# A change to a kernel

A Trainium2 kernel in raw Bass. Each change is traced through the code before it is run; then its result is given, and at the end why.

## The inputs

From the reference program:

~~~python
kernel_name = 'mk_conv_seq_d2_conv_nchw384_r4_2826e3'
~~~

The reference program's inputs, by name, type and shape:

~~~text
x: float32 [16, 96, 56, 56]
L0_conv_dw_w: float32 [96, 1, 7, 7]
L0_conv_dw_b: float32 [96]
L0_conv_ln_w: float32 [96]
L0_conv_ln_b: float32 [96]
L0_conv_w1: float32 [96, 384]
L0_conv_b1: float32 [384]
L0_conv_grn_gamma: float32 [384]
L0_conv_grn_beta: float32 [384]
L0_conv_w2: float32 [384, 96]
L0_conv_b2: float32 [96]
L1_conv_weight: float32 [96, 1, 3, 3]
L1_conv_bias: float32 [96]
~~~

## The kernel

This version passes the check below. Parts that the changes do not touch are left out, as marked.

~~~python
from contextlib import ExitStack
import numpy as np
import concourse.bass as bass
from concourse import mybir
ALU = mybir.AluOpType
ACT = mybir.ActivationFunctionType
AX = mybir.AxisListType
F32 = mybir.dt.float32
F32R = mybir.dt.float32r
BF16 = mybir.dt.bfloat16
I32 = mybir.dt.int32
U32 = mybir.dt.uint32
NIMG, C, H, W = 16, 96, 56, 56
HID = 4 * C
HW = H * W
PAIR = 2 * W
NPAIR = H // 2
JP = NPAIR + 1
CB = 4
# ... lines 20 to 29 stand in the diff
NBODY = NBATCH // 2
HALO = 2
SLOTS = NPAIR + 2 * HALO
NPIX = NIMG * NPAIR
NCOL = NIMG * JP
LSTEP = 64
TW = 2 * LSTEP
LPAD = LSTEP
CH = 448
NCH = HW // CH
MT = HID // 128
# ... lines 41 to 47 left out
SQ_SPLIT = 4
SQ_WIDE = SQ_SPLIT * CH
Z_USES = ((NCH + 1) // 2, NCH // 2)
LEAD = 2
FIRST_LEAD = 3
def need(eng, sem, value):
    if isinstance(value, int) and value <= 0:
        return
    eng.wait_ge(sem, value)
def forwards(v, n):
    (part, (bank, _), (step, _)) = v.ap
    return bass.AP(tensor=v.tensor, offset=v.offset + W - 1,
                   ap=[part, [W, n], [bank, 2], [-1, W]])
def z_slot(p, t):
    return 2 * p + t % 2
def build(nc, x, dw_w, dw_b, ln_w, ln_b, w1, b1, grn_gamma, grn_beta, w2, b2, cw, cb, out):
    y_dram = nc.dram_tensor("y_scratch", (NIMG, C, H, W), F32)
    z_dram = nc.dram_tensor("z_scratch", (NIMG, C, H, W), F32)
    st_dram = nc.dram_tensor("stats_scratch", (NIMG, HW), F32)
    KA, KC = 4, 2
    lines_a = nc.dram_tensor("lines_a", (LPAD + C * TW * KA + TW + LPAD,), F32)
    lines_c = nc.dram_tensor("lines_c", (LPAD + C * TW * KC + TW + LPAD,), BF16)
    with ExitStack() as ctx:
        def sb(name, shape, dt=F32):
            return ctx.enter_context(nc.sbuf_tensor(name, shape, dt))
        def sem(name):
            return ctx.enter_context(nc.semaphore(name))
        ident = sb("ident", [128, 128])
# ... lines 76 to 104 left out
        class Carve:
            def __init__(self, region, limit):
                self.region, self.limit, self.at = region, limit, 0
            def __call__(self, parts, *dims):
                size = int(np.prod(dims))
                v = self.region[0:parts, self.at:self.at + size]
                self.at += size
                assert self.at <= self.limit, self.at
                if len(dims) > 1:
                    names = "abcdef"[:len(dims)]
                    v = v.rearrange(f"p ({' '.join(names)}) -> p {' '.join(names)}",
# ... lines 116 to 129 stand in the diff
        rstd = conv(TW, NPIX)
        var = conv(TW, NPIX)
        root = conv(TW, NPIX)
        rstd_in = conv(TW, NPIX)
        res1 = conv(IG * NPAIR, G * PAIR)
        wa = conv(C, 49)
        wc = conv(C, 9)
        wc1 = conv(C, 9)
        wc2 = conv(C, 9)
        wc3 = conv(C, 9)
        la = conv(C, KA * TW)
        lc = conv(C, KC * TW)
        w1r = conv(C, HID)
        w1g = conv(C, HID)
        lcb = conv(C, KC * TW // 2).bitcast(BF16)
        zrow = conv(1, TW + LPAD)
        bq = [conv(TW, C) for _ in range(3)]
        toep_b = toep[:, 0, 0:2].rearrange("p c n -> p (c n)").bitcast(BF16).rearrange("p (s c n) -> p s c n", s=2, c=CB)
# ... lines 148 to 160 left out
        BANK = 512
        psum = ctx.enter_context(nc.psum_tensor("psum", [128, 8, BANK], F32))
        bank = [psum[:, i, :] for i in range(8)]
        p_conv, p_in = bank[2:4], psum[:, 0:2, :]
        p_back = {"a": [psum[:, 4:6, :]], "c": [psum[:, 4:6, :], psum[:, 6:8, :]]}
        mean = bank[6][:, 0:NPIX]
# ... lines 167 to 175 left out
        t_first = [sem(f"t_first{k}") for k in range(CB)]
        consts = sem("consts")
        prep = sem("prep")
        dve_chain = sem("dve_chain")
        halo = sem("halo")
        lines_made = sem("lines_made")
        lines_out = sem("lines_out")
# ... lines 183 to 194 stand in the diff
        stat_t = sem("stat_t")
        stat_rows = sem("stat_rows")
        stat_out = sem("stat_out")
        y_in = [sem("y_in0"), sem("y_in1")]
        x_in = [sem(f"x_in{t}") for t in range(NCH)]
        r_in = [sem("r_in0"), sem("r_in1")]
        r_first = sem("r_first")
        t_in = [[sem(f"t_in{p}_{t}") for t in range(NCH)] for p in range(2)]
# ... lines 203 to 213 left out
        grn_step = sem("grn_step")
        w2_ready = sem("w2_ready")
        o_done = sem("o_done")
        v_ready = sem("v_ready")
        r_ready = sem("r_ready")
# ... lines 219 to 238 stand in the diff
            if S is stages["a"]:
                need(eng, S["yt"], CB * b + s + 1)
            elif s == CB - 1:
                need(eng, S["ytd"], b + 1)
            else:
                need(eng, S["yt"], (CB - 1) * b + s + 1)
        def bodies(eng, body, peeled=1):
            for it in range(peeled):
                body(it, it == 0, False)
            with eng.Fori(peeled, NBODY - 1) as it:
                body(it, False, False)
            body(NBODY - 1, False, True)
        def steps(eng, step):
            step(0, 0)
            step(1, 1)
            step(2, 0)
            with eng.Fori(1, (NIMG - 2) // 2) as q:
                step(2 * q + 1, 1)
                step(2 * q + 2, 0)
            step(NIMG - 1, 1)
            step(NIMG, 0)
        x_v = x.rearrange("b c h w -> b c (h w)")
        y_v = y_dram.ap().rearrange("b c h w -> b c (h w)")
        z_v = z_dram.ap().rearrange("b c h w -> b c (h w)")
        out_v = out.rearrange("b c h w -> b c (h w)")
        NSMALL = 8
        def by_vector(i, m, part):
            return isinstance(i, int) and (i == 0 and (part == 0 or m == 0) or i == NIMG - 1 and part == 1 and m == 0)
        V_FIRST, V_LAST = MT + 1, 1
        def act_squares(i, m, part):
            if isinstance(i, int) and i == 0:
# ... lines 270 to 291 stand in the diff
                sp.dma_start(lines.ap()[0:LPAD].rearrange("(o n) -> o n", o=1), zrow[:, 0:LPAD]).then_inc(lines_out, 16)
# ... lines 293 to 339 stand in the diff
                sp.wait_ge(stages["a"][f"st{s}"], 64 * NBODY)
            sp.wait_ge(lines_out, 6 * 16)
            def load_y(i, p):
                sp.dma_start(yraw[:, p, :], y_v[i]).then_inc(y_in[p], 16)
            def load_next(i, p, t):
                need(sp, scale_done, NCH * (i - 2) + t + 1)
                cols = slice(CH * t, CH * t + CH)
                sp.dma_start(yraw[:, p, cols], y_v[i][:, cols]).then_inc(t_in[p][t], 16)
                sp.dma_start(rb[:, p, cols], st_dram.ap().rearrange("(i o) t -> i o t", o=1)[i][:, cols].to_broadcast([C, CH])).then_inc(t_in[p][t], 16)
            def load_x(i, t):
                need(sp, v_ready, NCH * (i - 1) + t + 1)
                sp.dma_start(xr[:, CH * t:CH * t + CH], x_v[i][:, CH * t:CH * t + CH]).then_inc(x_in[t], 16)
            def store_z(i, p, t):
                sp.wait_ge(z_ready, NCH * i + t + 1)
                sp.dma_start(z_v[i][:, CH * t:CH * t + CH], zt[:, z_slot(p, t), :]).then_inc(z_out[z_slot(p, t)], 16)
            def step(i, p, more_y=True, more_x=True):
# ... lines 356 to 362 left out
            sp.wait_ge(r_in[0], 16)
# ... lines 364 to 368 left out
            step(1, 1)
            step(2, 0)
            with sp.Fori(1, (NIMG - 4) // 2) as q:
                step(2 * q + 1, 1)
                step(2 * q + 2, 0)
# ... lines 374 to 395 stand in the diff
        def _(pool):
            pool.memset(ident[:, :], 0.0).then_inc(prep, 1)
            pool.iota(rk[:, :].bitcast(I32), pattern=[[1, C]], base=1, channel_multiplier=0).then_inc(prep, 1)
            pool.memset(ones[:, :], 1.0).then_inc(consts, 1)
            pool.memset(halves[:, :], 0.5).then_inc(prep, 1)
            pool.wait_ge(prep, 3)
            pool.affine_select(out=ident[:, :], in_=ident[:, :], compare_op=ALU.not_equal, fill=1.0,
                               base=0, pattern=[[-1, 128]], channel_multiplier=1).then_inc(consts, 1)
            pool.wait_ge(consts, 2)
            A = stages["a"]
            pool.wait_ge(halo, 1)
            def table_low(b, s, p):
                pool.wait_ge(A["th"], CB * b + s + 1)
                need(pool, A["conv"], CB * (b - 2) + s + 1)
                pool.tensor_tensor(toep_l[:, p, s, :], toep[:, p, s, :], toep_h[:, p, s, :].bitcast(F32), ALU.subtract).then_inc(A["tl"], 1)
            for s in range(CB):
                table_low(0, s, 0)
            def add(it, first, last):
                for k in range(2 * CB):
# ... lines 415 to 420 left out
                    pool.wait_ge(wel, 3 * n + 3)
# ... lines 422 to 424 left out
            pool.wait_ge(stages["a"]["conv"], C)
            def low(i, p, t):
# ... lines 427 to 429 left out
                pool.tensor_tensor(yl[:, CH * t:CH * t + CH], ct[:, (t + p) % 2, :], yh[:, CH * t:CH * t + CH].bitcast(F32),
                                   ALU.subtract).then_inc(yn_ready, 1)
            def step(i, p):
# ... lines 433 to 442 left out
            pool.wait_ge(h_done, MT * NCH * NIMG)
# ... lines 444 to 447 left out
            def tables(it, first, last):
                for p in range(2):
                    b = 2 * it + p
                    pool.wait_ge(S[f"t{p}"], 16 * (b - p) + 32)
                    need(pool, S["conv"], CB * (b - 1))
                    pool.sem_inc(tables_turn, 1)
                    pool.wait_ge(halo, 5)
                    pool.tensor_copy(toep_h[:, p, :, 0:KC * TW], toep_b[:, p]).then_inc(S["th"], 1)
            bodies(pool, tables)
        @block.tensor
        def _(pe):
            pe.wait_ge(consts, 2)
            def bias_products():
# ... lines 461 to 463 left out
                    nc.tensor.matmul(bank[7][:, t:t + 1], w1r[:, 128 * t:128 * t + 128], lnb[:, :], start=True, stop=True)
                nc.tensor.matmul(bank[7][0:C, LSTEP:LSTEP + HID], ones[0:C, 0:C], w1g, start=True, stop=True)
                for t in range(MT):
                    mm = nc.tensor.matmul(bank[7][0:C, 8:9], w2r[:, t, :], bet[:, t:t + 1], start=(t == 0), stop=(t == MT - 1))
                mm.then_inc(b1_mm, 1)
# ... lines 469 to 500 stand in the diff
                        evicted(pe, S, b - 1, s + 2)
# ... lines 502 to 509 stand in the diff
                            pe.wait_ge(S["tl"], channel + 1)
                        mm = nc.tensor.matmul(p_conv[s % 2][:, 0:NCOL], w[:, p, s, TW * k:TW * k + TW],
                                              v[:, p, s, slot0 + k:slot0 + k + JP, :].rearrange("p j i -> p (j i)"),
# ... lines 513 to 532 stand in the diff
                    tin(0, u, 0)
                def body(it, first, last):
                    for p in range(2):
                        b = 2 * it + p
                        if between and first and p == 1:
                            between()
                        for s in range(G):
                            turns = TURN0 if first and p == 0 else TURN
                            if not (last and p == 1):
                                for u in turns[s]:
                                    tin(b + 1, u, 1 - p)
# ... lines 544 to 555 stand in the diff
            pe.wait_ge(stat_in, 1)
            for g in range(G):
                for r in range(2):
                    a = LSTEP * (1 - r)
                    mm = nc.tensor.transpose(p_stat[0:IG * NPAIR, 1 - r, W * g:W * g + W],
                                             rstd_in[a:a + W, IG * NPAIR * g:IG * NPAIR * (g + 1)], ident[a:a + W, a:a + W])
            mm.then_inc(stat_t, 1)
            def up(i, p, t):
                pe.wait_ge(yn_ready, NCH * i + t + 1)
                for m in range(MT):
                    need(pe, gelu_done, MT * (NCH * i + t) + m + 1 - MT)
                    w, cols = slice(128 * m, 128 * m + 128), slice(CH * t, CH * t + CH)
                    nc.tensor.matmul(p_h[m][:, 0:CH], w1h[:, w], yh[:, cols], start=True, stop=False)
                    nc.tensor.matmul(p_h[m][:, 0:CH], w1h[:, w], yl[:, cols], start=False, stop=False)
                    nc.tensor.matmul(p_h[m][:, 0:CH], w1l[:, w], yh[:, cols], start=False, stop=True).then_inc(h_done, 1)
            def down(i, p, t):
# ... lines 572 to 575 left out
                for m in range(MT):
                    mm = nc.tensor.matmul(p_o[k][0:C, 0:CH], w2s[:, p, m, :], hid[p][:, m, CH * t:CH * t + CH],
                                          start=(m == 0), stop=(m == MT - 1))
                mm.then_inc(o_done, 1)
            def step(i, p):
# ... lines 581 to 595 left out
        def _(act):
            for dst, src, done in ((wc, cw.rearrange("c o h w -> c (o h w)"), c_in),
                                   (bq[0], cb.rearrange("(o c) -> o c", o=1).to_broadcast([TW, C]), c_in),
                                   (bias_a[:, :], dw_b.rearrange("(o c) -> o c", o=1).to_broadcast([TW, C]), bias_in),
# ... lines 600 to 605 left out
                act.dma_start(dst, src, allow_slow_non_contiguous=True).then_inc(done, 16)
            act.wait_ge(prep, 3)
            nc.scalar.activation(gnx[:, :], halves[:, :], ACT.Identity)
            act.wait_ge(halo, 1)
            def conv_stage(S, bias, scale, rows_too):
                def xt_copy(b, u, p):
                    act.wait_ge(S["tin"], 2 * b + u + 1)
# ... lines 613 to 638 stand in the diff
                    elif s == 0:
                        act.wait_ge(S[f"t{p}"], 16 * (b - p) + 32 * p)
                    need(act, S["conv"], CB * (b - 2) + s + 1)
                    nc.scalar.activation(toep_h[:, p, s, :], toep[:, p, s, :], ACT.Identity).then_inc(S["th"], 1)
                for u in range(2):
                    if rows_too and u == 1:
                        table_high(0, 0, 0)
                    xt_copy(0, u, 0)
                if rows_too:
                    for s in range(1, CB):
                        table_high(0, s, 0)
                def body(it, first, last):
                    for p in range(2):
                        b = 2 * it + p
                        for s in range(G):
                            if not (last and p == 1):
                                for u in (TURN0 if first and p == 0 else TURN)[s]:
                                    xt_copy(b + 1, u, 1 - p)
                                if rows_too:
                                    for q in (AHEAD0 if first and p == 0 else AHEAD)[s]:
# ... lines 659 to 669 stand in the diff
                if by_vector(i, m, part):
                    return
                t0, t1 = ((0, SQ_SPLIT), (SQ_SPLIT, NCH))[part]
                act.wait_ge(gelu_done, MT * (NCH * i + t1 - 1) + m + 1)
                need(act, sq_act, act_squares(i, m, part))
                nc.scalar.activation(sqd[:, 0:CH * (t1 - t0)], hid[p][:, m, CH * t0:CH * t1], ACT.Square,
                                     accum_out=ss[:, p, m, part:part + 1]).then_inc(sq_act, 1)
            def with_constant(i, t):
                cols = slice(CH * t, CH * t + CH)
                act.wait_ge(x_in[t], 16 * i + 16)
                nc.scalar.activation(xr[:, cols], xr[:, cols], ACT.Identity, bias=cvec[:, 0:1], scale=FIX).then_inc(xc_ready, 1)
# ... lines 681 to 683 left out
            act.dma_start(st_dram.ap().rearrange("(g i) (m t) -> (i m) g t", i=IG, t=PAIR),
                          res1.rearrange("p (g t) -> p g t", g=G)).then_inc(stat_out, 16)
            act.wait_ge(stat_out, 16)
            first = st_dram.ap().rearrange("(i o) t -> i o t", o=1)
            act.dma_start(rb[:, 0, 0:CH], first[0][:, 0:CH].to_broadcast([C, CH])).then_inc(r_first, 16)
            act.dma_start(rb[:, 0, CH:HW], first[0][:, CH:HW].to_broadcast([C, HW - CH])).then_inc(r_in[0], 16)
            act.dma_start(rb[:, 1, :], first[1].to_broadcast([C, HW])).then_inc(r_in[1], 16)
            def step(i, p):
                fixed = isinstance(i, int)
                tail = fixed and i == NIMG
                if not tail:
                    need(act, o_done, NCH * (i - 1))
# ... lines 696 to 703 left out
                        nc.scalar.activation(hid[p][:, m, CH * t:CH * t + CH], p_h[m][:, 0:CH], ACT.Gelu, bias=b1g[:, m:m + 1]).then_inc(gelu_done, 1)
                    if SQ_SPLIT <= t:
                        squares(i, p, t - SQ_SPLIT, 0)
                if not tail:
# ... lines 708 to 713 stand in the diff
        def _(dve):
            chain = [0]
            def link(ins):
                chain[0] += 1
                ins.then_inc(dve_chain, 1)
                dve.wait_ge(dve_chain, chain[0])
            def clear_halos():
                for v in (xt_h, xt_l):
                    for slots in (slice(0, HALO), slice(HALO + NPAIR, SLOTS)):
                        ins = dve.memset(v[:, :, :, slots, :].bitcast(F32), 0.0)
                return ins
# ... lines 725 to 729 left out
            at = LSTEP - 3
# ... lines 731 to 752 left out
            at = LSTEP - 1
# ... lines 754 to 759 left out
            link(dve.tensor_tensor(bq[1], bq[1], bq[2].bitcast(I32), ALU.subtract))
            link(dve.scalar_tensor_tensor(out=bq[1], in0=bq[1], scalar=0.0, in1=bq[2].bitcast(I32), op0=ALU.is_lt, op1=ALU.subtract))
            link(dve.scalar_tensor_tensor(out=bq[1], in0=bq[1], scalar=-1.0 / FIX, in1=bq[0], op0=ALU.mult, op1=ALU.subtract))
# ... lines 763 to 766 left out
            def finish_setup():
                dve.wait_ge(b1_mm, 1)
                dve.tensor_tensor(b1g[:, :], bank[7][:, 0:MT], b1t[:, :], ALU.add)
                link(dve.scalar_tensor_tensor(out=w1g, in0=bank[7][0:C, LSTEP:LSTEP + HID], scalar=-1.0 / C, in1=w1g, op0=ALU.mult, op1=ALU.add))
                link(dve.tensor_copy(w1h[:, :], w1g))
                dve.tensor_tensor(w1l[:, :], w1g, w1h[:, :].bitcast(F32), ALU.subtract).then_inc(b1_made, 1)
# ... lines 773 to 787 stand in the diff
                def body(it, first, last):
                    for p in range(2):
                        b = 2 * it + p
                        if between and first and p == 1:
                            between()
                        for s in range(G):
                            if not (last and p == 1):
                                for u in (TURN0 if first and p == 0 else TURN)[s]:
                                    low_part(S, b + 1, u, 1 - p)
                            update(b, s, p)
                            if first_thing and first and p == 0 and s == 2:
                                first_thing()
                bodies(dve, body)
            def update(b, s, p):
# ... lines 802 to 808 stand in the diff
                dve.scalar_tensor_tensor(out=dsq[:, s % 2, :], in0=dev, scalar=ck[:, bass.ds(n, 1)], in1=dev, op0=ALU.mult, op1=ALU.mult).then_inc(wel, 1)
            conv_stage(A, update, setup, finish_setup)
            dve.wait_ge(wel, 3 * C)
            dve.wait_ge(m2_done, C)
            dve.tensor_scalar(var, m2, 1.0 / C, LN_EPS, ALU.mult, ALU.add).then_inc(var_ready, 1)
            def in_order(to, v):
                to = to.rearrange("p (n h) -> p h n", h=RP)
                v = v.rearrange("p (q n) -> p q n", q=RP)
                low, high = slice(0, LSTEP), slice(LSTEP, TW)
                dve.tensor_copy(to[low], v[low])
                dve.tensor_copy(to[high, 0:RP - 1], v[high, 1:RP])
                return dve.tensor_copy(to[high, RP - 1], v[high, 0])
# ... lines 821 to 828 left out
            dve.tensor_copy(res1.rearrange("p (g h w) -> p g h w", g=G, h=2), forwards(p_stat[0:IG * NPAIR], G)).then_inc(stat_rows, 1)
# ... lines 830 to 850 left out
            def squares(i, p, m, part):
                t0, t1 = ((0, SQ_SPLIT), (SQ_SPLIT, NCH))[part]
                dve.wait_ge(gelu_done, MT * (NCH * i + t1 - 1) + m + 1)
                need(dve, sq_dve, vector_squares[0])
                v = hid[p][:, m, CH * t0:CH * t1]
                dve.scalar_tensor_tensor(out=sqv[:, 0:CH * (t1 - t0)], in0=v, scalar=1.0, in1=v, op0=ALU.mult, op1=ALU.mult,
                                         accum_out=ss[:, p, m, part:part + 1]).then_inc(sq_dve, 1)
# ... lines 858 to 863 left out
            def grn_scale(i, p):
# ... lines 865 to 876 left out
                for m in range(MT):
                    ins = dve.tensor_scalar(w2s[:, p, m, :], w2r[:, m, :], gsc[:, m:m + 1], None, ALU.mult)
                ins.then_inc(w2_ready, 1)
            def residual(i, p, t):
                n = NCH * i + t
                dve.wait_ge(o_done, n + 1)
# ... lines 883 to 888 left out
            def above(i, p, t):
                k = (t + p) % 2
                dve.wait_ge(r_ready, NCH * i + t + 1)
                dve.tensor_tensor(dt, vt[k], rt[:, k, :], ALU.subtract).then_inc(d_ready, 1)
            def floor_of(i, p, t):
# ... lines 894 to 896 left out
                dve.scalar_tensor_tensor(out=zt[:, z_slot(p, t), :], in0=dt, scalar=0.0, in1=rt[:, k, :],
                                         op0=ALU.is_lt, op1=ALU.subtract).then_inc(z_ready, 1)
            def step(i, p):
# ... lines 900 to 935 left out
            normalise(0, 0, 0)
            steps(dve, step)
            S = stages["c"]
            def out_copy(b, s, p):
# ... lines 940 to 961 stand in the diff
def kernel(**inputs):
    import numpy as _np
    import concourse.bacc as _bacc
    from concourse import mybir as _mybir
# ... lines 966 to 972 left out
    args.append(nc.dram_tensor("out_0_dram", (NIMG, C, H, W), F32, kind="ExternalOutput").ap())
# ... lines 974 to 976 left out
~~~

## The check

Each version is built for the chip and then run in the instruction-level simulator with its race detector on. The run must end, and the outputs must be finite and agree with the reference within bounds. A version can fail by a data race, a semaphore race, a deadlock, NaN or inf, wrong values, a read of memory that it has not written, or a refusal by the build. The simulator fills memory that was never written with NaN and refuses most reads of bytes that still belong to an earlier tile. The race detector takes semaphore waits and drains, with what follows from them, as order. Queue order serves between TensorE's matmuls and transposes, except in the row-tile case below; on another engine it does not order a compute instruction's write after an earlier compute instruction's read, whatever the distance. It also counts as data races, when nothing orders them, two engines on one PSUM bank and 32-partition quadrant, reads included; two matmuls from different row tiles of one tiling mode into one bank and quadrant; and two Pool instructions in which different Q7 cores both read or both write the same 16 partitions, the cores being counted from each operand's start partition. A wait on an engine's compute instruction covers its earlier compute instructions. Most reads of SBUF or PSUM bytes last written under another tensor's name are refused, padding included.

## Change 1, to the kernel above

~~~diff
--- before.py
+++ after.py
@@ -20,10 +20,9 @@
 RUN = 8 * W
 NRUN = H // 8
 RP = 4
-CR = CB * NRUN
-CM = 4 * CR
-HM = 2 * CR
-NI = NIMG // 4
+NM = NIMG * NRUN
+NH = NIMG // 2
+HOLE = 8
 IG = 4
 G = NIMG // IG
 NBATCH = C // CB
@@ -116,14 +115,14 @@
                                     **{n: d for n, d in zip(names[1:], dims[1:])})
                 return v
         conv, conv_r = Carve(arena, ARENA), Carve(arena_r, ARENA_R)
-        xin = conv(LSTEP + HM, 2, NI, RUN)
+        xin = conv(TW, 2, CB, RUN)
         toep = conv(PAIR, 2, CB, KA * TW)
         toep_h = conv_r(PAIR, 2, CB, KA * TW)
         toep_l = conv_r(PAIR, 2, CB, KA * TW)
         xt_h = conv_r(PAIR, 2, CB, SLOTS, NIMG)
         xt_l = conv_r(PAIR, 2, CB, SLOTS, NIMG)
-        yt = conv(TW, 2, RP, NIMG, CR)
-        ost = conv(CM, 2, NI, RUN)
+        yt = conv(TW, 2, CB, RP + 1, NM)
+        ost = conv(NM, 2, CB, RUN)
         m2 = conv(TW, NPIX)
         dev = conv(TW, NPIX)
         dsq = conv(TW, 2, NPIX)
@@ -183,12 +182,13 @@
         w1_made = sem("w1_made")
         b1_mm = sem("b1_mm")
         b1_made = sem("b1_made")
-        stages = {k: {n: sem(f"{k}_{n}") for n in ("x0", "x1", "t0", "t1", "st0", "st1", "th", "tl", "tin", "xh", "xt",
+        stages = {k: {n: sem(f"{k}_{n}") for n in ("x00", "x01", "x10", "x11", "t0", "t1", "st0", "st1", "th", "tl", "tin", "xh", "xt",
                                                    "conv", "yt", "ytd", "back", "out")} for k in "ac"}
         wel = sem("wel")
         tables_turn = sem("tables_turn")
         m2_done = sem("m2_done")
-        c_early = [sem(f"c_early{b}") for b in range(2)]
+        c_early = [[sem(f"c_early{b}_{u}") for u in range(2)] for b in range(2)]
+        c_late = [sem(f"c_late{b}") for b in range(2)]
         var_ready = sem("var_ready")
         root_ready = sem("root_ready")
         stat_in = sem("stat_in")
@@ -219,20 +219,26 @@
         d_ready = sem("d_ready")
         z_ready = sem("z_ready")
         z_out = [sem(f"z_out{i}") for i in range(4)]
-        def turned(v, p, u, half, c):
-            i = 2 * IG * half + IG * u
-            return v[:, p, 2 * c:2 * c + 2, HALO:HALO + NPAIR, i:i + IG].rearrange("p c (m h) i -> p c m h i", h=RP)
+        def turned(v, p, u, half):
+            return v[:, p, 2 * u:2 * u + 2, HALO:HALO + NPAIR, NH * half:NH * half + NH].rearrange("p c (m h) n -> p c m h n", h=RP)
         def in_pair(S, b, u):
             return psum[:, 2 * u:2 * u + 2, :] if isinstance(b, int) and b == 0 else p_in
-        def in_bank(S, b, u, half, c):
-            v = in_pair(S, b, u)[0:PAIR, half, 0:RP * IG * CR]
-            return v.rearrange("p (h i c m) -> p c m h i", h=RP, i=IG, c=CB)[:, 2 * c:2 * c + 2]
-        def turned_back(s, p):
-            to = yt[:, p].rearrange("p q i (c m) -> p q c i m", c=CB)[:, :, s]
-            even = p_conv[s % 2][:, 0:NIMG * NPAIR].rearrange("p (m q i) -> p q i m", q=RP, i=NIMG)
-            odd = p_conv[s % 2][:, NIMG:NCOL].rearrange("p (m q i) -> p q i m", q=RP, i=NIMG)
+        def in_bank(S, b, u, half):
+            v = in_pair(S, b, u)[0:PAIR, half, :]
+            return v.rearrange("p (c h n m) -> p c m h n", c=2, h=RP, m=HOLE)[:, :, 0:NRUN]
+        def turned_back(S, s, p):
+            to = yt[:, p, s].rearrange("p h (n m) -> p h n m", n=NIMG)
+            cols = p_conv[s % 2][:, 0:NCOL]
+            if S is stages["c"]:
+                (part, (step, _)) = cols.ap
+                rows = bass.AP(tensor=cols.tensor, offset=cols.offset, ap=[part, [NIMG, RP + 1], [step, NIMG], [RP * NIMG, NRUN]])
+                return ((to, rows, slice(0, TW)),)
+            even = cols[:, 0:NIMG * NPAIR].rearrange("p (m h n) -> p h n m", h=RP, n=NIMG)
+            odd = cols[:, NIMG:NCOL].rearrange("p (m h n) -> p h n m", h=RP, n=NIMG)
             low, high = slice(0, LSTEP), slice(LSTEP, TW)
             return ((to[:, 1:RP], odd[:, 0:RP - 1], slice(0, TW)), (to[low, 0], even[low, 0], low), (to[high, 0], odd[high, RP - 1], high))
+        def two_before(b, s, p):
+            return (b, s - 2, p) if s >= 2 else (b - 1, s + 2, 1 - p)
         def rows_group(p, s):
             return ost[:, p, s, :].rearrange("p (n r w) -> p n r w", r=2, w=W)
         def evicted(eng, S, b, s):
@@ -270,22 +276,32 @@
                 return max(m - 1, 0)
             n = 2 * MT * i - V_FIRST + MT * part + m
             return n - V_LAST if isinstance(i, int) and i == NIMG - 1 and part == 1 and m > 0 else n
-        def in_part(g):
-            at = LSTEP * (g // 2) + CR * (g % 2)
-            return slice(at, at + CR)
-        def image_rows(v, g):
-            return v.rearrange("(a i q) c (m t) -> a q (c m) i t", a=2, q=2, t=RUN)[g // 2][g % 2]
+        def image_runs(v, c):
+            return v.rearrange("n c (m t) -> c n m t", t=RUN)[bass.ds(c, 1)].rearrange("o n m t -> (o n) m t")
+        def load_runs(eng, src, c, images, p, k, done):
+            whole = bass.AP(tensor=src.tensor, offset=src.offset + c * HW, ap=[[C * HW, images], [RUN, HOLE], [1, RUN]])
+            eng.dma_start(xin[0:HOLE * images, p, k, :], whole).then_inc(done, 16)
+        def load_image(eng, src, c, k, p, n, done):
+            at = HOLE * (NIMG - 1)
+            eng.dma_start(xin[at:at + NRUN, p, k:k + n, :], src[NIMG - 1].rearrange("c (m t) -> m c t", t=RUN)[:, c:c + n]).then_inc(done, 16)
+        def load_tables(eng, S, lines, kt, buf, b, s):
+            for r in range(2):
+                shifted = bass.AP(tensor=lines, offset=b * (CB * kt * TW) + LPAD + r * LSTEP - (W - 1),
+                                  ap=[[1, W], [kt * TW, CB], [1, kt * TW]])
+                eng.dma_start(buf[W * r:W * r + W, s, :, 0:kt * TW], shifted).then_inc(S[f"t{s}"], 16)
         block = ctx.enter_context(nc.Block())
         @block.sync
         def _(sp):
-            def load_rows(S, src, b, s):
-                for g in range(4):
-                    sp.dma_start(xin[in_part(g), s, :, :], image_rows(src, g)[bass.ds(b * CR, CR)]).then_inc(S[f"x{s}"], 16)
+            def load_channel(S, src, b, k, p):
+                done = S[f"x{p}{k // 2}"]
+                if isinstance(b, int) and CB * b + k == C - 1:
+                    load_runs(sp, src, C - 1, NIMG - 1, p, k, done)
+                    load_image(sp, src, C - 1, k, p, 1, done)
+                else:
+                    load_runs(sp, src, CB * b + k, NIMG, p, k, done)
             sp.dma_start(wa, dw_w.rearrange("c o h w -> c (o h w)")).then_inc(dw_in, 16)
-            def half_rows(half):
-                for g in (2 * half, 2 * half + 1):
-                    sp.dma_start(xin[in_part(g), 0, :, :], image_rows(x_v, g)[0:CR]).then_inc(stages["a"]["x0"], 16)
-            half_rows(0)
+            for k in range(2):
+                load_channel(stages["a"], x_v, 0, k, 0)
             def store_lines(lines, made, zrow, kt):
                 end = LPAD + C * TW * kt
                 sp.dma_start(lines.ap()[LPAD:end].rearrange("(c n) -> c n", c=C), made).then_inc(lines_out, 16)
@@ -293,47 +309,51 @@
                 sp.dma_start(lines.ap()[end:end + TW + LPAD].rearrange("(o n) -> o n", o=1), zrow).then_inc(lines_out, 16)
             sp.wait_ge(lines_made, 1)
             store_lines(lines_a, la, zrow, KA)
-            half_rows(1)
+            for k in range(2, CB):
+                load_channel(stages["a"], x_v, 0, k, 0)
             sp.wait_ge(lines_out, 3 * 16)
-            def load_tables(S, lines, kt, buf, b, s):
-                for r in range(2):
-                    shifted = bass.AP(tensor=lines, offset=b * (CB * kt * TW) + LPAD + r * LSTEP - (W - 1),
-                                      ap=[[1, W], [kt * TW, CB], [1, kt * TW]])
-                    sp.dma_start(buf[W * r:W * r + W, s, :, 0:kt * TW], shifted).then_inc(S[f"t{s}"], 16)
             def tables_a(b, s):
                 need(sp, stages["a"]["tl"], CB * (b - 1))
-                load_tables(stages["a"], lines_a, KA, toep, b, s)
+                load_tables(sp, stages["a"], lines_a, KA, toep, b, s)
             def tables_c(b, s):
                 need(sp, stages["c"]["th"], b - 1)
-                load_tables(stages["c"], lines_c, KC, toep_b, b, s)
-            def conv_transfers(S, src, dst, tables, lag):
-                runs_of = dst.rearrange("(i g) c (m t) -> g (c m) i t", g=IG, t=RUN)
-                def store(b, s):
-                    sp.wait_ge(S["out"], G * b + G)
-                    for g in range(IG):
-                        sp.dma_start(runs_of[g][bass.ds(b * CR, CR)], ost[CR * g:CR * g + CR, s, :, :]).then_inc(S[f"st{s}"], 16)
+                load_tables(sp, stages["c"], lines_c, KC, toep_b, b, s)
+            def conv_transfers(S, src, dst, tables):
+                def store(b, k, p):
+                    sp.wait_ge(S["out"], CB * b + k + 1)
+                    sp.dma_start(image_runs(dst, CB * b + k), ost[:, p, k, :]).then_inc(S[f"st{p}"], 16)
                 def body(it, first, last):
-                    for s in range(2):
-                        b = 2 * it + s
-                        if not (last and s == 1) and not (isinstance(b, int) and b == 0):
-                            need(sp, S["tin"], 2 * b)
-                            load_rows(S, src, b + 1, 1 - s)
-                            tables(b + 1, 1 - s)
-                        if not (isinstance(b, int) and b < lag):
-                            store(b - lag, (s + lag) % 2)
-                bodies(sp, body, 2)
-                for b in range(NBATCH - lag, NBATCH):
-                    store(b, b % 2)
+                    for p in range(2):
+                        b = 2 * it + p
+                        for k in range(CB):
+                            if not last:
+                                need(sp, S["tin"], 2 * b + k // 2 + 1)
+                                load_channel(S, src, b + 2, k, p)
+                                if k == 0:
+                                    tables(b + 2, p)
+                            if k >= 2 and not (first and p == 0):
+                                store(b - 1, k - 2, 1 - p)
+                            if k < 2 and not first:
+                                store(b - 2, k + 2, p)
+                body(0, True, False)
+                with sp.Fori(1, NBODY - 2) as it:
+                    body(it, False, False)
+                body(NBODY - 2, False, False)
+                body(NBODY - 1, False, True)
+                for n in range(C - 6, C):
+                    b, k = divmod(n, CB)
+                    store(b, k, b % 2)
             for k in range(CB):
                 for r in range(2):
                     shifted = bass.AP(tensor=lines_a, offset=k * (KA * TW) + LPAD + r * LSTEP - (W - 1), ap=[[1, W], [1, KA * TW]])
                     sp.dma_start(toep[W * r:W * r + W, 0, k, :], shifted).then_inc(t_first[k], 16)
-            load_rows(stages["a"], x_v, 1, 1)
+            for k in range(CB):
+                load_channel(stages["a"], x_v, 1, k, 1)
             tables_a(1, 1)
             for dst, src in ((w1r, w1),
                              (w2r[:, :, :], w2.rearrange("(t p) c -> p t c", p=128))):
                 sp.dma_start(dst, src).then_inc(small_in, 16)
-            conv_transfers(stages["a"], x_v, y_v, tables_a, 2)
+            conv_transfers(stages["a"], x_v, y_v, tables_a)
             sp.wait_ge(lines_made, 2)
             store_lines(lines_c, lcb, zrow.bitcast(BF16)[:, 0:TW + LPAD], KC)
             for s in range(2):
@@ -374,22 +394,12 @@
             step(NIMG - 3, 1)
             step(NIMG - 2, 0, more_y=False)
             step(NIMG - 1, 1, more_y=False)
-            def first_rows(b, g, i0, i1, done):
-                sp.dma_start(xin[in_part(g), b, i0:i1, :], image_rows(z_v, g)[CR * b:CR * b + CR][:, i0:i1]).then_inc(done, 16)
-            sp.wait_ge(o_done, NCH * (NIMG - 1))
-            for k in range(4):
-                sp.wait_ge(z_out[k], 16 * Z_USES[k % 2] * (NIMG // 2 - 1))
-            for b in range(2):
-                for g in range(4):
-                    first_rows(b, g, 0, NI - g // 2, c_early[b])
-                tables_c(b, b)
             step(NIMG, 0, more_y=False, more_x=False)
             for k in range(4):
                 sp.wait_ge(z_out[k], 16 * Z_USES[k % 2] * NIMG // 2)
             for b in range(2):
-                for g in (2, 3):
-                    first_rows(b, g, NI - 1, NI, stages["c"][f"x{b}"])
-            conv_transfers(stages["c"], z_v, out_v, tables_c, 3)
+                load_image(sp, z_v, CB * b, 0, b, CB, c_late[b])
+            conv_transfers(stages["c"], z_v, out_v, tables_c)
             for s in range(2):
                 sp.wait_ge(stages["c"][f"st{s}"], 64 * NBODY)
         @block.gpsimd
@@ -469,32 +479,30 @@
             def conv_stage(S, kt, slot0, parts, between=None):
                 def tin_waits(b, u, p):
                     if S is stages["c"] and isinstance(b, int) and b < 2:
-                        if u == 0:
-                            pe.wait_ge(c_early[b], 64)
-                        else:
-                            pe.wait_ge(S[f"x{b}"], 32)
-                    elif u == 0:
-                        pe.wait_ge(S[f"x{p}"], 32 * (b - p) + (64 if S is stages["a"] else 32))
+                        pe.wait_ge(c_early[b][u], 32)
+                        pe.wait_ge(c_late[b], 16)
+                    else:
+                        pe.wait_ge(S[f"x{p}{u}"], 16 * (b - p) + (32 if S is stages["a"] else 0))
                     need(pe, S["xt"], 4 * b + 2 * u - (2 if isinstance(b, int) and b == 0 else 0))
                 def tin(b, u, p):
-                    for h in range(RP):
-                        for i in range(2):
-                            at = HM * (2 * h + i)
+                    for c in range(2):
+                        for h in range(RP):
+                            at = LSTEP * (RP * c + h)
                             for half in range(2):
                                 q = LSTEP * half
-                                mm = nc.tensor.transpose(in_pair(S, b, u)[0:PAIR, half, at:at + HM],
-                                                         xin[q:q + HM, p, 2 * u + i, PAIR * h:PAIR * h + PAIR],
-                                                         ident[q:q + HM, q:q + HM])
+                                mm = nc.tensor.transpose(in_pair(S, b, u)[0:PAIR, half, at:at + LSTEP],
+                                                         xin[q:q + LSTEP, p, 2 * u + c, PAIR * h:PAIR * h + PAIR],
+                                                         ident[q:q + LSTEP, q:q + LSTEP])
                     mm.then_inc(S["tin"], 1)
-                def convolve(b, s, p, then_back, then_turn):
+                def convolve(b, s, p, backs, then_turn):
                     n = CB * b + s
                     if S is stages["a"]:
                         pe.wait_ge(S["th"], n + 1)
                     channel = n
-                    if s == 0:
-                        if S is stages["c"]:
-                            pe.wait_ge(S["th"], b + 1)
-                        pe.wait_ge(S["xt"], 4 * b + 4)
+                    if s == 0 and S is stages["c"]:
+                        pe.wait_ge(S["th"], b + 1)
+                    if s % 2 == 0:
+                        pe.wait_ge(S["xt"], 4 * b + s + 2)
                     if s >= 2:
                         evicted(pe, S, b, s - 2)
                     elif not (isinstance(b, int) and b == 0):
@@ -502,8 +510,8 @@
                     todo = [(k, w, v) for k in range(kt) for w, v in parts]
                     for n, (k, w, v) in enumerate(todo):
                         if n == len(todo) - 1:
-                            if then_back:
-                                back_waits(b - 1, s)
+                            for q in backs:
+                                back_waits(*q)
                             for q in then_turn:
                                 tin_waits(*q)
                         if w is toep_l and k == 0:
@@ -513,20 +521,16 @@
                                               start=(n == 0), stop=(n == len(todo) - 1))
                     mm.then_inc(S["conv"], 1)
                 outs = p_back["a" if S is stages["a"] else "c"]
-                def back_waits(b, s):
-                    if s == 0:
-                        if S is stages["c"]:
-                            evicted(pe, S, b, CB - 2)
-                        evicted(pe, S, b, CB - 1)
-                    need(pe, S["out"], G * b + s + 1 - len(outs))
-                    if between and isinstance(b, int) and (b, s) == (0, 1):
-                        pe.wait_ge(b1_made, 2)
+                def back_waits(b, s, p):
+                    evicted(pe, S, b, s)
+                    need(pe, S["out"], CB * b + s + 1 - len(outs))
                 def back(b, s, p):
                     for h in range(RP):
                         for r in range(2):
-                            q = LSTEP * (1 - r)
-                            rows = yt[q:q + W, p, (h + 1 - r) % RP, IG * s:IG * s + IG].rearrange("p i m -> p (i m)")
-                            mm = nc.tensor.transpose(outs[s % len(outs)][0:CM, 1 - r, W * h:W * h + W], rows, ident[q:q + W, q:q + W])
+                            q = LSTEP * r
+                            row = (h + r) % RP if S is stages["a"] else h + r
+                            mm = nc.tensor.transpose(outs[s % len(outs)][0:NM, r, W * h:W * h + W],
+                                                     yt[q:q + W, p, s, row], ident[q:q + W, q:q + W])
                     mm.then_inc(S["back"], 1)
                 for u in range(2):
                     tin_waits(0, u, 0)
@@ -544,12 +548,13 @@
                             then_turn = [(b + 1, u, 1 - p) for u in turns[s + 1]] if s + 1 < G else [(b + 2, u, p) for u in TURN[0]]
                             if last and (p == 1 or s + 1 == G):
                                 then_turn = []
-                            convolve(b, s, p, not (first and p == 0), then_turn)
-                            if not (first and p == 0):
-                                back(b - 1, s, 1 - p)
+                            backs = [] if first and p == 0 and s < 2 else [two_before(b, s, p)]
+                            convolve(b, s, p, backs, then_turn)
+                            for q in backs:
+                                back(*q)
                 bodies(pe, body)
-                for s in range(G):
-                    back_waits(NBATCH - 1, s)
+                for s in (2, 3):
+                    back_waits(NBATCH - 1, s, 1)
                     back(NBATCH - 1, s, 1)
             conv_stage(stages["a"], KA, 0, ((toep_h, xt_h), (toep_h, xt_l), (toep_l, xt_h)), bias_products)
             pe.wait_ge(stages["a"]["out"], C)
@@ -613,26 +618,23 @@
                     if u == 0:
                         need(act, S["conv"], CB * (b - 1))
                     for half in range(2):
-                        for c in range(2):
-                            ins = nc.scalar.activation(turned(xt_h, p, u, half, c), in_bank(S, b, u, half, c), ACT.Identity)
-                        ins.then_inc(S["xh"], 1)
+                        nc.scalar.activation(turned(xt_h, p, u, half), in_bank(S, b, u, half), ACT.Identity).then_inc(S["xh"], 1)
                 def yt_copy(b, s, p):
                     n = CB * b + s
                     act.wait_ge(S["conv"], n + 1)
                     if isinstance(b, int) and b == 0 and s == 0 and rows_too:
                         act.wait_ge(bias_in, 16)
-                    if s == 0:
-                        need(act, S["back"], G * (b - 1))
+                    need(act, S["back"], n + 1 - 2 * CB)
                     if S is stages["a"]:
                         need(act, wel, 3 * (n - 2 * CB) + 1)
-                    for to, cols, part in turned_back(s, p):
+                    for to, cols, part in turned_back(S, s, p):
                         ins = nc.scalar.activation(to, cols, ACT.Identity, bias=bias[part, bass.ds(n, 1)], scale=scale)
                     ins.then_inc(S["yt"], 1)
                 def out_copy(b, s, p):
                     act.wait_ge(S["back"], G * b + s + 1)
                     if s == 0:
                         need(act, S[f"st{p}"], 32 * (b - p))
-                    nc.scalar.activation(rows_group(p, s), forwards(p_back["a"][0][0:CM], RP), ACT.Identity).then_inc(S["out"], 1)
+                    nc.scalar.activation(rows_group(p, s), forwards(p_back["a"][0][0:NM], RP), ACT.Identity).then_inc(S["out"], 1)
                 def table_high(b, s, p):
                     if isinstance(b, int) and b == 0:
                         act.wait_ge(t_first[s], 32)
@@ -659,11 +661,11 @@
                                         table_high(b + 1, q, 1 - p)
                             if rows_too or s < CB - 1:
                                 yt_copy(b, s, p)
-                            if rows_too and not (first and p == 0):
-                                out_copy(b - 1, s, 1 - p)
+                            if rows_too and not (first and p == 0 and s < 2):
+                                out_copy(*two_before(b, s, p))
                 bodies(act, body)
                 if rows_too:
-                    for s in range(G):
+                    for s in (2, 3):
                         out_copy(NBATCH - 1, s, 1)
             conv_stage(stages["a"], bias_a, 1.0, True)
             def squares(i, p, m, part):
@@ -708,6 +710,12 @@
                     for m in range(MT):
                         squares(i, p, m, 1)
             steps(act, step)
+            for k in range(4):
+                act.wait_ge(z_out[k], 16 * Z_USES[k % 2] * (NIMG // 2 - k // 2))
+            for b in range(2):
+                for k in range(CB):
+                    load_runs(act, z_v, CB * b + k, NIMG - 1, b, k, c_early[b][k // 2])
+                load_tables(act, stages["c"], lines_c, KC, toep_b, b, b)
             act.wait_ge(halo, 5)
             conv_stage(stages["c"], bias_c, -1.0 / FIX, False)
         @block.vector
@@ -773,15 +781,11 @@
                 link(dve.tensor_tensor(cvec[:, :], bank[7][0:C, 8:9], b2c[:, :], ALU.add))
                 dve.tensor_scalar(cvec[:, :], cvec[:, :], FIX, None, ALU.mult).then_inc(b1_made, 1)
             A = stages["a"]
-            def runs(v):
-                return v.rearrange("p (a m) -> p a m", m=NRUN)
             def low_part(S, b, u, p):
                 for half in range(2):
                     dve.wait_ge(S["xh"], 4 * b + 2 * u + half + 1)
-                    for c in range(2):
-                        ins = dve.tensor_tensor(turned(xt_l, p, u, half, c), in_bank(S, b, u, half, c),
-                                                turned(xt_h, p, u, half, c).bitcast(F32), ALU.subtract)
-                    ins.then_inc(S["xt"], 1)
+                    dve.tensor_tensor(turned(xt_l, p, u, half), in_bank(S, b, u, half),
+                                      turned(xt_h, p, u, half).bitcast(F32), ALU.subtract).then_inc(S["xt"], 1)
             def conv_stage(S, update, first_thing=None, between=None):
                 for u in range(2):
                     low_part(S, 0, u, 0)
@@ -802,7 +806,7 @@
                 n = CB * b + s
                 dve.wait_ge(A["yt"], n + 1)
                 need(dve, wel, 3 * n)
-                dve.tensor_tensor(runs(dev), yt[:, p].rearrange("p q i (c m) -> p (q i) c m", c=CB)[:, :, s], runs(mean), ALU.subtract).then_inc(wel, 1)
+                dve.tensor_tensor(dev, yt[:, p, s, 0:RP].rearrange("p h x -> p (h x)"), mean, ALU.subtract).then_inc(wel, 1)
                 dve.wait_ge(wel, 3 * n + 1)
                 dve.scalar_tensor_tensor(out=mean, in0=dev, scalar=rk[:, bass.ds(n, 1)], in1=mean, op0=ALU.mult, op1=ALU.add).then_inc(wel, 1)
                 need(dve, m2_done, n - 1)
@@ -940,22 +944,22 @@
                 dve.wait_ge(S["back"], G * b + s + 1)
                 if s == 0:
                     need(dve, S[f"st{p}"], 32 * (b - p))
-                dve.tensor_copy(rows_group(p, s), forwards(p_back["c"][s % 2][0:CM], RP)).then_inc(S["out"], 1)
+                dve.tensor_copy(rows_group(p, s), forwards(p_back["c"][s % 2][0:NM], RP)).then_inc(S["out"], 1)
             def yt_copy(b, p):
                 s = CB - 1
                 n = CB * b + s
                 dve.wait_ge(S["conv"], n + 1)
-                need(dve, S["back"], G * (b - 1))
-                for to, cols, part in turned_back(s, p):
+                need(dve, S["back"], n + 1 - 2 * CB)
+                for to, cols, part in turned_back(S, s, p):
                     ins = dve.tensor_scalar(to, cols, -1.0 / FIX, bias_c[part, bass.ds(n, 1)], ALU.mult, ALU.add)
                 ins.then_inc(S["ytd"], 1)
             def last_batch(b, s, p):
                 if s == CB - 1:
                     yt_copy(b, p)
-                if not (isinstance(b, int) and b == 0):
-                    out_copy(b - 1, s, 1 - p)
+                if not (isinstance(b, int) and b == 0 and s < 2):
+                    out_copy(*two_before(b, s, p))
             conv_stage(S, last_batch)
-            for s in range(G):
+            for s in (2, 3):
                 out_copy(NBATCH - 1, s, 1)
 _INS = ["x", "L0_conv_dw_w", "L0_conv_dw_b", "L0_conv_ln_w", "L0_conv_ln_b", "L0_conv_w1", "L0_conv_b1",
         "L0_conv_grn_gamma", "L0_conv_grn_beta", "L0_conv_w2", "L0_conv_b2", "L1_conv_weight", "L1_conv_bias"]
~~~

### Trace

1. The hunks in order.
 - Constants: CR, CM, HM and NI go; NM = 16·7 = 112, NH = 8 and HOLE = 8 come.
 - Carve: xin and yt take new shapes; ost keeps its sizes.
 - Semaphores: x00..x11, a 2×2 c_early, and c_late.
 - Views: turned, in_bank, turned_back and two_before.
 - Loaders: image_runs, load_runs, load_image, and load_tables taking an engine.
 - SP: per-channel loads and stores, and the early stage-c loads removed.
 - PE: tin waits and transposes of 64 partitions, convolve, and back two channels later.
 - ACT: the copies, and the early stage-c loads added.
 - DVE: low_part, dev and out_copy.

2. Space. xin stays 2·4·448 = 3584 words and ost stays 3584. yt goes from 2·4·16·28 = 3584 to 2·4·5·112 = 4480, so it grows by 3584 bytes. ARENA is in left-out lines, so no total against its limit can be formed.

3. Input transposes. Each reads `xin[q:q+LSTEP, p, 2 * u + c, ...]` as [64, 112] and writes [112, 64] at column 64·(4c+h). The last one ends at 512, which fills the bank exactly. Half 0 (row tile 0) goes to one bank and half 1 (row tile 64) to the other. Do two row tiles meet in one bank? No: `half` selects the bank. The view `(c h n m)` with m = 8, cut to 0:7, gives 2·4·8·8 = 512 and skips the hole column.

4. Do 8 runs per image pass the tensor's end? A channel has 7 runs, so the eighth is run 0 of the next channel. Channel 95 of image 15 alone would overrun. `CB * b + k == C - 1` cuts that load to 15 images and adds load_image on partitions 120..126. Batch 23 is loaded from `body(NBODY - 2, False, False)` with b = 21, an int, so the branch is taken. Partition 127 keeps the earlier contents of the slot.

5. Stage a's turned_back keeps row h from even columns for the low half and shifted columns for the high half. Back bank r comes from partitions 64r, row (h+r)%4: bank 0 takes row h and bank 1 row (h+1)%4, which agrees with the old 1-r form. In stage c the AP reads pair 4m+h with h up to 4. The largest column is 16·28+15 = 463, below NCOL = 464. Row 4 is written in stage c before back reads it, and stage a never reads it. dev and mean share the order (h, n, m).

6. yt reuse: `need(act, S["back"], n + 1 - 2 * CB)` needs the back transpose of channel n-8, which used the same slot. DVE's yt_copy has the same wait. In PE, back for channel n-2 needs its yt, which ACT (in stage c DVE for s = 3) makes after convolve n-2. Is there a cycle with out_copy? In stage a ACT does yt_copy n and then out_copy n-2 (in stage c DVE does out_copy n-2), whose back follows convolve n. Every edge points backwards, so none forms.

7. Stores. Each batch adds 4·16 = 64 to st{p}, and out_copy waits 32·(b-p): batch 2 waits 64, batch 22 waits 704. All earlier stores are needed, since the next ones wait on this batch's out. The tail range 90..95 covers 22/2, 22/3 and 23/0..3; the last body ends with 22/0 and 22/1. The total is 12·64 = 768, equal to the final wait.

8. Early stage-c loads. ACT waits on slots 0,1 for 8 images and slots 2,3 for 7, so images 0..14 are in z_dram. c_early[b][u] gets two DMAs, 32. c_late[b] gets one load_image over four channels, 16, issued by SP after all of z. Both PE waits are full counts. What xin's bytes share with the middle stage is in left-out carve lines.

9. x semaphores in stage a, ordinary trips. load_channel adds 16 per channel to `S[f"x{p}{k // 2}"]`, so x11 gets 32 per odd batch. PE waits `16 * (b - p) + 32`: b = 1 gives 32, b = 3 gives 64, b = 21 gives 352. The load of b+2 waits `need(sp, S["tin"], 2 * b + k // 2 + 1)`, so no later batch fills an earlier count. These close.

10. Last trip: does the split of channel 95 keep the count? For b = 23, p = 1: k = 2 issues one load on x11; k = 3 issues load_runs with `.then_inc(done, 16)` and load_image with `.then_inc(done, 16)`, both on x11. So x11 starts at 352 and receives three increments of 16, ending at 400. PE's tin_waits(23, 1, 1) asks for 16·22+32 = 384. No line gives the last batch 48.

11. What covers the third DMA? Between its issue and `xin[64:128, 1, 3, ...]` being read by the transposes, PE's tin_waits(23, 1, 1) waits only on x11 ≥ 384 and on xt, which concerns PSUM. Any two of the three DMAs reach 384. The Trainium skill's DMA page says that completion is not FIFO per issuing engine, and that with several DMAs in flight on one semaphore a wait can pass before a given one has landed. SP's queue therefore does not decide which two are counted. The third increment is also unordered with the wait.

12. Stage c repeats it. x11 there starts with batch 3 and the wait is 16·(b-p): 352 for batch 23, while eleven batches give 352 and load_image adds 16, for 368. The unprotected xin read is a data race as well, though it follows from the same ambiguous wait. x10, x00 and x01 take no extra increment.

13. Weighing. Layouts, PSUM row tiles, stores and yt reuse close. The mismatch of 384 against 400 stands on every schedule, because three outstanding increments can meet a wait for two. It appears first in stage a's final batch. The forecast is a semaphore race on a_x11; the xin data race is the second form it could take.

Verdict before the run: it fails with a semaphore race (chance of passing: 10 in 100).

### Result

The version failed with a data race.

~~~text
PsumBankConflict: PSUM bank conflict (core 0): PE WRITE(psum) and the earlier Activation READ(psum) both use PSUM bank 2, partitions 0-31, and nothing orders them: the earlier instruction is Activation instruction #14 and engine PE is only synchronized with Activation instructions through #13.
Prior Instruction I-4251 : ACT Activation wait:S[a_tin]>=2 out=[dt.float32r@arena_r_set+9248:[[18816, 112], [512, 2], [16, 28], [1, 8]]] in=[dt.float32@psum_set+1024:[[4096, 112], [256, 2], [1, 7], [8, 32]], 0, 1, 0] func=ActivationFunctionType.Identity  update:S[a_xh]++1
Current Instruction I-1828 :  PE Matmult wait:S[a_xt]>=2 out=[dt.float32@psum_set+1024:[[4096, 128], [1, 464]]] in=[dt.float32r@arena_r_set+8192:[[18816, 112], [1, 464]], dt.float32r@arena_r_set:[[18816, 112], [1, 128]]] start_tensor_calc=True stop_tensor_calc=False tile_size=(128, 128) tile_position=(0, 0) 
~~~

## Trying a fix

PE's Matmult is `convolve(0, 0, 0, ...)` of stage a, writing bank 2 after `a_xt` >= 2. Activation #14, an `xt_copy` half that waits for `a_tin` >= 2, still reads bank 2. For batch 0, `in_pair` gives u = 1 `psum[:, 2:4]`, the banks of `p_conv`. The change replaced `4 * b + 4` by `4 * b + s + 2`, so u = 1's two `xt` increments are uncounted at s = 0. Batch 0 must wait for all four, in both stages; DVE gives them after `xh`, which covers ACT's reads as well. Later batches use `p_in` and may keep the split. Separately, steps 10 and 11 hold: channel 95 puts a third increment on x11. Its `load_image` needs its own semaphore, awaited by SP before `load_runs`, which suits loop-held PE waits too.

~~~diff
--- before.py
+++ after.py
@@ -183,5 +183,5 @@
         b1_mm = sem("b1_mm")
         b1_made = sem("b1_made")
-        stages = {k: {n: sem(f"{k}_{n}") for n in ("x00", "x01", "x10", "x11", "t0", "t1", "st0", "st1", "th", "tl", "tin", "xh", "xt",
+        stages = {k: {n: sem(f"{k}_{n}") for n in ("x00", "x01", "x10", "x11", "xi", "t0", "t1", "st0", "st1", "th", "tl", "tin", "xh", "xt",
                                                    "conv", "yt", "ytd", "back", "out")} for k in "ac"}
         wel = sem("wel")
@@ -296,6 +296,7 @@
                 done = S[f"x{p}{k // 2}"]
                 if isinstance(b, int) and CB * b + k == C - 1:
+                    load_image(sp, src, C - 1, k, p, 1, S["xi"])
+                    sp.wait_ge(S["xi"], 16)
                     load_runs(sp, src, C - 1, NIMG - 1, p, k, done)
-                    load_image(sp, src, C - 1, k, p, 1, done)
                 else:
                     load_runs(sp, src, CB * b + k, NIMG, p, k, done)
@@ -503,5 +504,5 @@
                         pe.wait_ge(S["th"], b + 1)
                     if s % 2 == 0:
-                        pe.wait_ge(S["xt"], 4 * b + s + 2)
+                        pe.wait_ge(S["xt"], 4 * b + (4 if isinstance(b, int) and b == 0 else s + 2))
                     if s >= 2:
                         evicted(pe, S, b, s - 2)
~~~

Both input transposes of batch 0 precede its first convolution, so waiting for four `xt` increments cannot deadlock, and it frees banks 2 and 3. With `xi`, x11 ends at 384 in stage a and 352 in stage c, the counts PE awaits, and the image load has landed before the last counted load starts. Two semaphores are added, likely within the limit. Remaining risks are aliases in left-out carve lines and the stale partition 127 in stage c. Chance of passing: 77 in 100.

The patched version passed the check.

The run confirms that the patched version passes, in the simulator and not on a chip. Both fixes were run together, so neither is proven alone. The patch cures the bank conflict, giving up the overlap of batch 0's first convolution with u = 1's copies; SP now also holds the last `load_runs` for `load_image`. "Batch 0 must wait for all four" is too strong: other banks for u = 1, free until a later wait, would also do. "Its `load_image` needs its own semaphore" is too strong as well: a PE wait for all three increments on x11 before the last batch's channels 94 and 95 are transposed would also do, where the code can tell that batch from the others.

## Why change 1 failed

PSUM must be guarded by bank and quadrant against every engine that still uses it, and the Trainium skill's PSUM page gives that rule. Before the change, `pe.wait_ge(S["xt"], 4 * b + 4)` stood before the first convolution of each batch. It guarded two things: the data in `xt_h` and `xt_l`, and in batch 0 also the banks lent to u = 1. The split kept the first guard and lost the second.

For the input count, a wait may serve two loads only if no third on that semaphore can stand in for one of them.

A chip can be harmed: the same page says that a TensorE write and a ScalarE read in one bank and quadrant at the same time raise `PSUM_COLLISION`, and the convolution may also overwrite transposes not yet copied. This was not tried on a chip.

The trace in hindsight. No step visited the split wait `pe.wait_ge(S["xt"], 4 * b + s + 2)`. Step 1 passes over convolve with one word, and step 3 checks the transposes' banks only for two row tiles, not for a second engine or a later writer. Step 11 mentions xt only as concerning PSUM. Setting `in_pair` at u = 1 beside `p_conv`, and putting b = 0, s = 0 into the new wait (2 where 4 stood), would have shown the fault.

Step 13's forecast is false: it names a semaphore race on a_x11 in the last batch as the failure, while batch 0 already conflicts in PSUM. The count in steps 10 to 12 does stand: a total of 400 against a wait of 384 in stage a, and 368 against 352 in stage c. The patched version moves the extra increment to `xi`, so the totals equal the waits. No run shows how the checker would have reported that fault.

To carry over. When one wait is split into smaller ones, list every buffer and PSUM bank the old value protected, including banks lent to another use in the first trip, and recompute the new value there.
